# A change to a kernel

A Trainium2 kernel in raw Bass. Each change is traced through the code before it is run; then its result is given, and at the end why.

## The inputs

The reference program's inputs, by name, type and shape:

~~~text
x: float32 [64, 128, 128]
ctx_1024: float32 [64, 77, 128]
L0_attn_w_in: float32 [128, 128]
L0_attn_b_in: float32 [128]
L0_attn_conv_w: float32 [128, 128, 3]
L0_attn_conv_b: float32 [128]
L0_attn_A_log: float32 [128, 16]
L0_attn_D: float32 [128]
L0_attn_w_B: float32 [16, 128]
L0_attn_b_B: float32 [16]
L0_attn_w_C: float32 [16, 128]
L0_attn_b_C: float32 [16]
L0_attn_w_d1: float32 [8, 128]
L0_attn_b_d1: float32 [8]
L0_attn_w_d2: float32 [128, 8]
L0_attn_b_d2: float32 [128]
L0_attn_w_out: float32 [128, 128]
L0_attn_b_out: float32 [128]
L0_xattn_Wq: float32 [1024, 128]
L0_xattn_bq: float32 [1024]
L0_xattn_Wkv: float32 [2048, 128]
L0_xattn_bkv: float32 [2048]
L0_xattn_Wo: float32 [128, 1024]
L0_xattn_bo: float32 [128]
L0_ffn_w1: float32 [128, 512]
L0_ffn_b1: float32 [512]
L0_ffn_w2: float32 [512, 128]
L0_ffn_b2: float32 [128]
L1_attn_g1: float32 [128]
L1_attn_Wq: float32 [1024, 128]
L1_attn_Wkv: float32 [128, 128]
L1_attn_Wout: float32 [128, 1024]
L1_attn_g2: float32 [128]
L1_xattn_Wq: float32 [128, 128]
L1_xattn_bq: float32 [128]
L1_xattn_Wk: float32 [128, 128]
L1_xattn_bk: float32 [128]
L1_xattn_Wv: float32 [128, 128]
L1_xattn_bv: float32 [128]
L1_ffn_w1_w: float32 [512, 128]
L1_ffn_w1_s: float32 [512]
L1_ffn_w2_w: float32 [512, 128]
L1_ffn_w2_s: float32 [512]
L1_ffn_h1_w: float32 [512, 512]
L1_ffn_h1_s: float32 [512]
L1_ffn_h2_w: float32 [512, 512]
L1_ffn_h2_s: float32 [512]
L1_ffn_w3_w: float32 [128, 512]
L1_ffn_w3_s: float32 [128]
~~~

## The kernel

This version passes the check below. Parts that the changes do not touch are left out, as marked.

~~~python
from contextlib import ExitStack
import numpy as np
import concourse.bass as bass
# ... lines 4 to 9 stand in the diff
BATCH, SEQ, C, CTX = 64, 128, 128, 77
TOK, CTOK = BATCH * SEQ, BATCH * CTX
EPS = 1e-5
STATES, RANK = 16, 8
HEADS, DH = 16, 64
PAIRS = HEADS // 2
FF = 512
FC = FF // 128
class Track:
    def __init__(self, nc, ctx, name, steps):
        self.sem = ctx.enter_context(nc.semaphore(name))
        self.steps = steps.split()
        self.turn = 0
    def step(self, name):
        assert self.steps[self.turn] == name, (self.steps[self.turn], name)
        self.turn = (self.turn + 1) % len(self.steps)
        return self.sem, 1
    def at(self, name, r):
        return self.sem, len(self.steps) * r + self.steps.index(name) + 1
def begun(r):
    return not isinstance(r, int) or r >= 0
# ... lines 31 to 34 left out
    for sem, v in marks:
# ... lines 36 to 49 left out
    N = NB * SEQ
    SLOTS = STATES
    xres = S["x"]
    with ExitStack() as ctx:
        def sb(name, shape, dt=F32):
            return ctx.enter_context(nc.sbuf_tensor("a_" + name, shape, dt))
        def ps(name, shape=(128, 512), dt=F32):
            return ctx.enter_context(nc.psum_tensor("a_" + name, list(shape), dt))
        def tr(name, steps):
            return Track(nc, ctx, "a_" + name, steps)
        xf = sb("xf", [128, 2, N])
        xt = sb("xt", [128, 2, N])
# ... lines 62 to 82 left out
        t1 = sb("t1", [128, N])
        t2 = sb("t2", [128, N])
# ... lines 85 to 87 left out
        py = ps("py")
# ... lines 89 to 95 left out
        vf = tr("vf", "sum sub ssum norm csum csub cssum cz clip silu gate relu delta")
        sf = tr("sf", "sq lnv rstd h conv csq clnv crstd e1 ln1 sg1 e2 ln2 sg2 bc hi absz ez lz mid")
        pef = tr("pef", "mean var h conv bc z")
# ... lines 99 to 113 left out
        def unit(g, p, k, lag, main, tail):
            if k >= lag:
                return (g, p, k - lag, SLOTS * g + k - lag) if main else None
            return (g - 1, 1 - p, k - lag + SLOTS, SLOTS * g + k - lag) if tail else None
# ... lines 118 to 436 left out
        def ps(name):
            return ctx.enter_context(nc.psum_tensor("p_" + name, [128, 512], F32))
# ... lines 439 to 470 left out
                V.tensor_scalar(cs3[:], S["center"], W["s3"], None, ALU.mult).then_inc(*vmade.step("cs3"))
# ... lines 472 to 484 left out
def cross_phase(nc, S, W):
    NB = 2
    G = BATCH // NB
    N = NB * SEQ
    NC = NB * CTX
    QH = 4
    SLOTS = NB * HEADS // QH
    xres = S["x"]
    with ExitStack() as ctx:
        def sb(name, shape, dt=F32):
            return ctx.enter_context(nc.sbuf_tensor("b_" + name, shape, dt))
        def ps(name):
            return ctx.enter_context(nc.psum_tensor("b_" + name, [128, 512], F32))
        def tr(name, steps):
            return Track(nc, ctx, "b_" + name, steps)
        xf = sb("xf", [128, 2, N])
        cf = sb("cf", [128, 2, NC])
        xt = sb("xt", [128, 2, N])
# ... lines 503 to 508 left out
        inv = sb("inv", [128, 4, QH])
        e = sb("e", [128, 4, QH * CTX])
        pn = sb("pn", [128, 2, QH * CTX])
        pt_sb = sb("pt_sb", [CTX, 2, QH * SEQ])
        attn = sb("attn", [128, 2, PAIRS, N])
        t2 = sb("t2", [128, N])
        t3 = sb("t3", [128, N])
        pscore = [ps("pscore0"), ps("pscore1")]
        ptr = [ps("ptr0"), ps("ptr1")]
        pattn = ps("pattn")
# ... lines 519 to 530 left out
        pes = tr("pes", "s")
        pet = tr("pet", "t")
        pea = tr("pea", "a")
        vmax = tr("vmax", "max sub")
        vsum = tr("vsum", "sum inv")
# ... lines 536 to 539 left out
        peo = tr("peo", "out var")
        so = tr("so", "sq ln rstd")
        vo = tr("vo", "out")
# ... lines 543 to 546 left out
        def unit(g, p, k, lag, main, tail):
            if k >= lag:
                return (g, p, k - lag, SLOTS * g + k - lag) if main else None
            return (g - 1, 1 - p, k - lag + SLOTS, SLOTS * g + k - lag) if tail else None
        with nc.Block() as block:
# ... lines 552 to 581 left out
                def step(g, p, front, main, tail):
                    for k in range(SLOTS):
                        if u := unit(g, p, k, 1, main, tail):
                            _, _, j, r = u
                            pool.wait_ge(*vsum.at("inv", r))
                            if begun(r - 2):
                                pool.wait_ge(*pet.at("t", r - 2))
                            gp.tensor_tensor(heads(pn[:, j % 2, :], CTX), heads(e[:, j % 4, :], CTX),
                                             over(inv[:, j % 4, :], CTX), ALU.mult).then_inc(*pnt.step("n"))
# ... lines 591 to 727 left out
            def _(dve):
                V = nc.vector
                def step(g, p, front, main, tail):
                    q = 1 - p
                    for k in range(SLOTS):
# ... lines 733 to 746 left out
                        if u := unit(g, p, k, 0, main, tail):
                            _, _, j, r = u
                            dve.wait_ge(*pes.at("s", r))
                            scores = heads(pscore[j % 2][:, 0:QH * CTX], CTX)
# ... lines 751 to 756 left out
                        if front and k < 4:
                            r = 4 * (g + 1) + k
                            dve.wait_ge(*peq.at("q", r))
                            if begun(g - 1) and k == 0:
                                dve.wait_ge(*pes.at("s", SLOTS * g - 1))
                            V.tensor_tensor(qt[:, q, 2 * k:2 * k + 2, :], pproj[0][:].rearrange("p (i t) -> p i t", i=2),
                                            over(W["bq"][:, 2 * k:2 * k + 2], N), ALU.add).then_inc(*qcopy.step("q"))
                        if tail and k == 7:
                            dve.wait_ge(*so.at("rstd", g - 1))
                            if begun(g - 2):
                                dve.wait_ge(store, 16 * g - 16)
                            V.scalar_tensor_tensor(out=xo[:, q, :], in0=pout[:, 0:N], scalar=S["c_bo"][:, 0:1], in1=t3[:],
                                                   op0=ALU.add, op1=ALU.mult).then_inc(*vo.step("out"))
                drive(dve, G, step)
def gelu_phase(nc, S, W):
    NB = 4
# ... lines 773 to 779 stand in the diff
            return ctx.enter_context(nc.sbuf_tensor("c_" + name, shape, dt))
        def ps(name):
            return ctx.enter_context(nc.psum_tensor("c_" + name, [128, 512], F32))
        def tr(name, steps):
            return Track(nc, ctx, "c_" + name, steps)
        xf = sb("xf", [128, 2, N])
        xt = sb("xt", [128, 2, N])
        xo = sb("xo", [128, 2, N])
        hb = sb("hb", [128, 2, N])
# ... lines 789 to 797 stand in the diff
        t3 = sb("t3", [128, N])
        ph = [ps("ph0"), ps("ph1")]
# ... lines 800 to 821 stand in the diff
        def unit(g, k, lag, main, tail):
            if k >= lag:
                return (g, k - lag, FC * g + k - lag) if main else None
            return (g - 1, k - lag + FC, FC * g + k - lag) if tail else None
# ... lines 826 to 837 left out
        with nc.Block() as block:
            @block.sync
            def _(sp):
                def step(g, p, main, tail, late):
# ... lines 842 to 846 left out
                    if main and not (isinstance(g, int) and g + 1 >= G):
                        ahead = at_columns(sp, (g + 1) * N, N)
# ... lines 849 to 852 left out
                        sp.dma_start(xf[:, 1 - p, :], xres[:, ahead]).then_inc(load, 16)
                    if late:
                        done = at_columns(sp, (g - 2) * N, N)
                        sp.wait_ge(*vo.at("out", g - 2))
# ... lines 857 to 859 left out
                sp.wait_ge(store, 16 * G)
            @block.gpsimd
            def _(pool):
# ... lines 863 to 868 stand in the diff
                            if begun(r - 2):
# ... lines 870 to 880 stand in the diff
                mm = nc.tensor.matmul
                def step(g, p, main, tail, late):
                    for k in range(FC):
                        if u := unit(g, k, 0, main, tail):
                            _, j, r = u
# ... lines 886 to 892 stand in the diff
                            pe.wait_ge(*vsum.at("s", g - 2))
                            pe.wait_ge(vo.sem, g - 2) if begun(g - 3) else None
                            mm(pc[:], S["center"], t1[:], start=True, stop=True).then_inc(*peo.step("center"))
                        if late and k == 1:
                            pe.wait_ge(*so.at("sq", g - 2))
                            mm(pv[:], S["mean"], t2[:], start=True, stop=True).then_inc(*peo.step("var"))
                        if u := unit(g, k, 3, main, tail):
                            gu, j, r = u
# ... lines 901 to 907 stand in the diff
            @block.scalar
# ... lines 909 to 933 stand in the diff
                            A(t2[:], pc[:], ACT.Square).then_inc(*so.step("sq"))
                        if late and k == 2:
                            nc.scalar.preload_act_table_set("natural_log_exp_and_others")
                            act.wait_ge(*peo.at("var", g - 2))
                            A(t3[:], pv[:], ACT.Ln, bias=S["eps"]).then_inc(*so.step("ln"))
# ... lines 939 to 952 stand in the diff
                            _, j, r = u
                            dve.wait_ge(*padd.at("y", r))
                            V.tensor_scalar(y[:, j % 2, :], y[:, j % 2, :], FINE, FINE, ALU.add, ALU.subtract
# ... lines 956 to 994 stand in the diff
    G = BATCH // NB
    N = NB * SEQ
    SLOTS = 8
# ... lines 998 to 1004 stand in the diff
        def sb(name, shape, dt=F32):
            return ctx.enter_context(nc.sbuf_tensor("d_" + name, shape, dt))
        def ps(name, width=512):
            return ctx.enter_context(nc.psum_tensor("d_" + name, [128, width], F32))
        def tr(name, steps):
            return Track(nc, ctx, "d_" + name, steps)
        xf = sb("xf", [128, 2, N])
        xt = sb("xt", [128, 2, N])
        xo = sb("xo", [128, 2, N])
        xn = sb("xn", [128, N])
        u2 = sb("u2", [128, N])
        u3 = sb("u3", [128, N])
        sq = sb("sq", [128, 2, 2 * N])
        ln = sb("ln", [128, 2, 2 * N])
        kn = sb("kn", [128, 2, N])
# ... lines 1020 to 1023 left out
        shift = sb("shift", [128, 1])
        pr = sb("pr", [128, 2, 2, QP * SEQ])
        den = sb("den", [128, QP * SEQ])
        attn = sb("attn", [128, 2, PAIRS, N])
        t1 = sb("t1", [128, N])
        t2 = sb("t2", [128, N])
        t3 = sb("t3", [128, N])
        pscore = ps("pscore", 1024)
        pattn = ps("pattn")
        pden = ps("pden")
        pq = [ps("pq0"), ps("pq1")]
        pn = ps("pn")
        pm = ps("pm")
# ... lines 1037 to 1040 left out
        pef = tr("pef", "var v")
        sf = tr("sf", "sq ln rstd")
        vf = tr("vf", "xn v")
        pep = tr("pep", "p")
        pen = tr("pen", "n")
        sqt = tr("sqt", "sq")
        vmx = tr("vmx", "max")
        spt = tr("spt", "ln rstd")
        vpt = tr("vpt", "unit")
        pes = tr("pes", "s")
        ext = tr("ext", "e0 e1")
        gmt = tr("gmt", "m0 m1")
# ... lines 1053 to 1073 stand in the diff
                def step(g, p, front, main, tail):
                    q = 1 - p
                    if main:
                        here = at_columns(sp, g * N, N)
                        if begun(g - 1):
                            if begun(g - 2):
                                both = [(load_t, 16 * g), vo.at("sum", g - 2)]
# ... lines 1081 to 1083 left out
                        sp.dma_start(xt[:, p, :], xres[:, here]).then_inc(load_t, 16)
                    if front and not (isinstance(g, int) and g + 2 >= G):
                        ahead = at_columns(sp, (g + 2) * N, N)
# ... lines 1087 to 1099 left out
            def _(pool):
                gp = nc.gpsimd
# ... lines 1102 to 1108 left out
                def step(g, p, front, main, tail):
                    for j in range(UNITS):
                        if main:
                            r = UNITS * g + j
                            for odd in range(2):
                                pool.wait_ge(*ext.at(f"e{odd}", r))
                                half = pr[:, j % 2, odd, :].rearrange("p (i t) -> p i t", i=QP)
                                gp.tensor_tensor(half, half, keep[:].unsqueeze(1).to_broadcast([128, QP, SEQ]), ALU.mult
                                                 ).then_inc(*gmt.step(f"m{odd}"))
                drive(pool, G, step)
            @block.tensor
            def _(pe):
# ... lines 1121 to 1127 stand in the diff
                    for odd in range(2):
                        half = slice(64 * odd, 64 * odd + 64)
                        op = mm(pscore[:, 512 * odd:512 * (odd + 1)].rearrange("p (i t) -> p i t", i=QP),
                                kn[half, p, SEQ * b:SEQ * (b + 1)],
# ... lines 1132 to 1138 stand in the diff
                    if j == 0:
                        pe.wait_ge(*vf.at("v", g))
                    for bank, w in ((pattn, vv[:, p, b, :]), (pden, ones[:])):
                        for odd in range(2):
# ... lines 1143 to 1211 stand in the diff
                drive(pe, G, step)
            @block.scalar
            def _(act):
# ... lines 1215 to 1277 stand in the diff
                            A(t3[:], t3[:], ACT.Exp, scale=-0.5).then_inc(*so.step("rstd2"))
                drive(act, G, step)
            @block.vector
            def _(dve):
                V = nc.vector
                SC = V.scalar_tensor_tensor
# ... lines 1284 to 1328 stand in the diff
                            dve.wait_ge(*vo.at("norm", g - 1))
                            dve.wait_ge(load_t, 16 * g)
                            V.tensor_tensor(t1[:], t1[:], xt[:, q, :], ALU.add).then_inc(*vo.step("sum"))
                        if tail and k == 7:
# ... lines 1333 to 1335 left out
                            V.tensor_tensor(xo[:, q, :], pm[:, 0:N], t3[:], ALU.mult).then_inc(*vo.step("out"))
                drive(dve, G, step)
def single_phase(nc, S, W):
    NB = 4
    G = BATCH // NB
    N = NB * SEQ
    NC = NB * CTX
    xres = S["x"]
    with ExitStack() as ctx:
        def sb(name, shape, dt=F32):
            return ctx.enter_context(nc.sbuf_tensor("e_" + name, shape, dt))
        def ps(name):
            return ctx.enter_context(nc.psum_tensor("e_" + name, [128, 512], F32))
        def tr(name, steps):
            return Track(nc, ctx, "e_" + name, steps)
        xf = sb("xf", [128, 2, N])
        cf = sb("cf", [128, 2, NC])
        xt = sb("xt", [128, 2, N])
# ... lines 1354 to 1358 left out
        pn = sb("pn", [128, NC])
        pt_sb = sb("pt_sb", [CTX, 2, N])
        small = sb("small", [128, 3, NB])
        t2 = sb("t2", [128, N])
        t3 = sb("t3", [128, N])
        pq = ps("pq")
# ... lines 1365 to 1368 left out
        po = ps("po")
# ... lines 1370 to 1374 left out
        pef = tr("pef", "q k v")
        sf = tr("sf", "q k")
        vf = tr("vf", "v")
# ... lines 1378 to 1381 left out
        peo = tr("peo", "out var")
        so = tr("so", "sq ln rstd")
        vo = tr("vo", "out")
# ... lines 1385 to 1462 left out
                def step(g, p, front, main, tail):
                    if main:
                        pool.wait_ge(*vm.at("inv", g))
                        if begun(g - 1):
                            pool.wait_ge(*pem.at("t", g - 1))
                        nc.gpsimd.tensor_tensor(heads(pn[:]), heads(e[:]), over(small[:, 2, :]), ALU.mult
                                                ).then_inc(*gm.step("n"))
# ... lines 1470 to 1526 left out
    N = NB * SEQ
    SLOTS = 2 * FC
    xres = S["x"]
    with ExitStack() as ctx:
        def sb(name, shape, dt=F32):
            return ctx.enter_context(nc.sbuf_tensor("f_" + name, shape, dt))
        def ps(name):
            return ctx.enter_context(nc.psum_tensor("f_" + name, [128, 512], F32))
        def tr(name, steps):
            return Track(nc, ctx, "f_" + name, steps)
        xf = sb("xf", [128, 2, N])
        xt = sb("xt", [128, 2, N])
# ... lines 1539 to 1541 left out
        hb = sb("hb", [128, FC, N])
        hc = sb("hc", [128, FC, N])
        t2 = sb("t2", [128, N])
        t3 = sb("t3", [128, N])
        pab = [ps("pa"), ps("pb")]
        ph = [ps("ph0"), ps("ph1")]
        po = ps("po")
# ... lines 1549 to 1554 left out
        pef = tr("pef", "ab")
        sf = tr("sf", "tanh")
        vf = tr("vf", "half prod")
        pem = tr("pem", "h")
        sm = tr("sm", "gelu")
        peo = tr("peo", "out var")
        so = tr("so", "sq ln rstd")
        vo = tr("vo", "out")
# ... lines 1563 to 1689 left out
        po = ctx.enter_context(nc.psum_tensor("s_po", [128, 512], F32))
# ... lines 1691 to 1694 left out
        W = S["W"]
# ... lines 1696 to 1714 left out
                nc.tensor.matmul(po[:, 0:128], wo[:], S["center"][:], start=True, stop=True)
                nc.tensor.matmul(po[:, 128:129], S["center"][:], W["b_out"], start=True, stop=True
                                 ).then_inc(*made.step("p"))
# ... lines 1718 to 1754 left out
    at, out = 0, {}
# ... lines 1756 to 1762 left out
        def sb(name, shape, dt=F32):
            return ctx.enter_context(nc.sbuf_tensor(name, shape, dt))
        S, W = {}, {}
# ... lines 1766 to 1805 left out
    I = {k: _np.asarray(v) for k, v in inputs.items()}
# ... lines 1807 to 1836 left out
    center = one - f(1 / 128)
# ... lines 1838 to 1845 left out
    given, A = {}, {}
# ... lines 1847 to 1849 left out
        A[name] = nc.dram_tensor("in_" + name, a.shape, _mybir.dt.from_np(a.dtype), kind="ExternalInput").ap()
# ... lines 1851 to 1854 left out
~~~

## The check

Each version is built for the chip and then run in the instruction-level simulator with its race detector on. The run must end, and the outputs must be finite and agree with the reference within bounds. A version can fail by a data race, a semaphore race, a deadlock, NaN or inf, wrong values, a read of memory that it has not written, or a refusal by the build. The simulator fills memory that was never written with NaN and refuses most reads of bytes that still belong to an earlier tile.

## Change 1, to the kernel above

~~~diff
--- before.py
+++ after.py
@@ -4,6 +4,7 @@
 from concourse import mybir
 F32 = mybir.dt.float32
 BF16 = mybir.dt.bfloat16
+I32 = mybir.dt.int32
 ALU = mybir.AluOpType
 ACT = mybir.ActivationFunctionType
 AX = mybir.AxisListType.X
@@ -773,7 +774,7 @@
     G = BATCH // NB
     N = NB * SEQ
     FINE = 1.5 * 2 ** 23 / 256
-    KNOT = 1.5 * 2 ** 23 / 4
+    KNOTS = 64
     xres = S["x"]
     with ExitStack() as ctx:
         def sb(name, shape, dt=F32):
@@ -789,9 +790,10 @@
         left = sb("left", [128, 2, N])
         frac = sb("frac", [128, 4, N])
         gl = sb("gl", [128, 4, N])
-        gr = sb("gr", [128, 2, N])
+        rise = sb("rise", [128, 2, N])
         y = sb("y", [128, 2, N])
-        quarter = sb("quarter", [128, 1])
+        at_left = sb("at_left", [128, 1])
+        at_right = sb("at_right", [128, 1])
         ob = sb("ob", [128, N])
         t1 = sb("t1", [128, N])
         t2 = sb("t2", [128, N])
@@ -800,22 +802,21 @@
         po = [ps("po0"), ps("po1")]
         pc = ps("pc")
         pv = ps("pv")
+        pg = [ps("pg0"), ps("pg1")]
         load = ctx.enter_context(nc.semaphore("c_load"))
         load_t = ctx.enter_context(nc.semaphore("c_load_t"))
         store = ctx.enter_context(nc.semaphore("c_store"))
-        set_up = tr("set_up", "quarter")
+        set_up = tr("set_up", "left right")
         peh = tr("peh", "h")
-        hbt = tr("hbt", "hb")
         knots = tr("knots", "left right")
-        vfix = tr("vfix", "x left frac")
-        pdiff = tr("pdiff", "d")
-        vslope = tr("vslope", "t")
+        vfix = tr("vfix", "x left")
+        pfrac = tr("pfrac", "f")
+        vslope = tr("vslope", "d t")
         padd = tr("padd", "y")
         vround = tr("vround", "y")
         pe2 = tr("pe2", "o")
         so = tr("so", "sq ln rstd")
         vo = tr("vo", "out")
-        sobias = tr("sobias", "o")
         vobround = tr("vobround", "o")
         vsum = tr("vsum", "s")
         peo = tr("peo", "center var")
@@ -863,6 +864,13 @@
                 gp = nc.gpsimd
                 def step(g, p, main, tail, late):
                     for k in range(FC):
+                        if u := unit(g, k, 1, main, tail):
+                            _, j, r = u
+                            pool.wait_ge(*vfix.at("left", r))
+                            if begun(r - 4):
+                                pool.wait_ge(*padd.at("y", r - 4))
+                            gp.tensor_tensor(frac[:, j, :], hb[:, j % 2, :], left[:, j % 2, :], ALU.subtract
+                                             ).then_inc(*pfrac.step("f"))
                         if u := unit(g, k, 2, main, tail):
                             _, j, r = u
                             pool.wait_ge(*vslope.at("t", r))
@@ -870,11 +878,6 @@
                                 pool.wait_ge(*pe2.at("o", r - 2))
                             gp.tensor_tensor(y[:, j % 2, :], frac[:, j, :], gl[:, j, :], ALU.add
                                              ).then_inc(*padd.step("y"))
-                        if u := unit(g, k, 1, main, tail):
-                            _, j, r = u
-                            pool.wait_ge(*knots.at("right", r))
-                            gp.tensor_tensor(gr[:, j % 2, :], gr[:, j % 2, :], gl[:, j, :], ALU.subtract
-                                             ).then_inc(*pdiff.step("d"))
                 drive3(pool, step)
             @block.tensor
             def _(pe):
@@ -886,7 +889,7 @@
                             if j == 0:
                                 pe.wait_ge(load, 16 * g + 16)
                             if begun(r - 2):
-                                pe.wait_ge(*hbt.at("hb", r - 2))
+                                pe.wait_ge(*vfix.at("x", r - 2))
                             mm(ph[j % 2][:], W["w1"][:, 128 * j:128 * (j + 1)], xf[:, p, :], start=True, stop=True
                                ).then_inc(*peh.step("h"))
                         if late and k == 0:
@@ -901,7 +904,7 @@
                             pu = p if k >= 3 else 1 - p
                             pe.wait_ge(*vround.at("y", r))
                             if j == 0 and begun(gu - 2):
-                                pe.wait_ge(sobias.sem, gu - 1)
+                                pe.wait_ge(*vobround.at("o", gu - 2))
                             mm(po[pu][:], W["w2"][:, 128 * j:128 * (j + 1)], y[:, j % 2, :], start=j == 0,
                                stop=j == FC - 1).then_inc(*pe2.step("o"))
                 drive3(pe, step)
@@ -909,25 +912,18 @@
             def _(act):
                 A = nc.scalar.activation
                 nc.scalar.preload_act_table_set("gelu_and_others")
-                act.wait_ge(*set_up.at("quarter", 0))
+                act.wait_ge(*set_up.at("right", 0))
                 def step(g, p, main, tail, late):
                     for k in range(FC):
-                        if u := unit(g, k, 0, main, tail):
-                            _, j, r = u
-                            act.wait_ge(*peh.at("h", r))
-                            if begun(r - 2):
-                                act.wait_ge(*vfix.at("frac", r - 2))
-                            A(hb[:, j % 2, :], ph[j % 2][:], ACT.Identity, bias=W["b1"][:, j:j + 1]
-                              ).then_inc(*hbt.step("hb"))
                         if u := unit(g, k, 1, main, tail):
                             _, j, r = u
-                            act.wait_ge(*vfix.at("frac", r))
+                            act.wait_ge(*vfix.at("left", r))
                             if begun(r - 4):
                                 act.wait_ge(*padd.at("y", r - 4))
-                            A(gl[:, j, :], left[:, j % 2, :], ACT.Gelu).then_inc(*knots.step("left"))
+                            A(gl[:, j, :], left[:, j % 2, :], ACT.Gelu, bias=at_left[:]).then_inc(*knots.step("left"))
                             if begun(r - 2):
-                                act.wait_ge(*vslope.at("t", r - 2))
-                            A(gr[:, j % 2, :], left[:, j % 2, :], ACT.Gelu, bias=quarter[:]
+                                act.wait_ge(*vslope.at("d", r - 2))
+                            A(pg[j % 2][:], left[:, j % 2, :], ACT.Gelu, bias=at_right[:]
                               ).then_inc(*knots.step("right"))
                         if late and k == 0:
                             act.wait_ge(*peo.at("center", g - 2))
@@ -939,14 +935,12 @@
                             act.wait_ge(*so.at("ln", g - 2))
                             A(t3[:], t3[:], ACT.Exp, scale=-0.5).then_inc(*so.step("rstd"))
                             nc.scalar.preload_act_table_set("gelu_and_others")
-                        if tail and k == 3:
-                            act.wait_ge(*pe2.at("o", FC * g - 1))
-                            A(ob[:], po[1 - p][:], ACT.Identity, bias=W["b2"]).then_inc(*sobias.step("o"))
                 drive3(act, step)
             @block.vector
             def _(dve):
                 V = nc.vector
-                V.memset(quarter[:], 0.25).then_inc(*set_up.step("quarter"))
+                V.memset(at_left[:], -FINE).then_inc(*set_up.step("left"))
+                V.memset(at_right[:], 0.25 - FINE).then_inc(*set_up.step("right"))
                 def step(g, p, main, tail, late):
                     for k in range(FC):
                         if u := unit(g, k, 3, main, tail):
@@ -956,39 +950,41 @@
                                             ).then_inc(*vround.step("y"))
                         if u := unit(g, k, 2, main, tail):
                             _, j, r = u
-                            dve.wait_ge(*pdiff.at("d", r))
+                            dve.wait_ge(*knots.at("right", r))
+                            V.tensor_tensor(rise[:, j % 2, :], pg[j % 2][:], gl[:, j, :], ALU.subtract
+                                            ).then_inc(*vslope.step("d"))
+                            dve.wait_ge(*pfrac.at("f", r))
+                            dve.wait_ge(*vslope.at("d", r))
                             V.scalar_tensor_tensor(out=frac[:, j, :], in0=frac[:, j, :], scalar=4.0,
-                                                   in1=gr[:, j % 2, :], op0=ALU.mult, op1=ALU.mult
+                                                   in1=rise[:, j % 2, :], op0=ALU.mult, op1=ALU.mult
                                                    ).then_inc(*vslope.step("t"))
                         if u := unit(g, k, 0, main, tail):
                             _, j, r = u
-                            dve.wait_ge(*hbt.at("hb", r))
-                            V.tensor_scalar(hb[:, j % 2, :], hb[:, j % 2, :], FINE, FINE + 0.125, ALU.add, ALU.subtract
+                            dve.wait_ge(*peh.at("h", r))
+                            if begun(r - 2):
+                                dve.wait_ge(*pfrac.at("f", r - 2))
+                            V.tensor_scalar(hb[:, j % 2, :], ph[j % 2][:], W["b1"][:, j:j + 1], FINE, ALU.add, ALU.add
                                             ).then_inc(*vfix.step("x"))
                             dve.wait_ge(*vfix.at("x", r))
                             if begun(r - 2):
                                 dve.wait_ge(*knots.at("right", r - 2))
-                            V.tensor_scalar(left[:, j % 2, :], hb[:, j % 2, :], KNOT, KNOT, ALU.add, ALU.subtract
-                                            ).then_inc(*vfix.step("left"))
-                            if begun(r - 4):
-                                dve.wait_ge(*padd.at("y", r - 4))
-                            dve.wait_ge(*vfix.at("left", r))
-                            V.scalar_tensor_tensor(out=frac[:, j, :], in0=hb[:, j % 2, :], scalar=0.125,
-                                                   in1=left[:, j % 2, :], op0=ALU.add, op1=ALU.subtract
-                                                   ).then_inc(*vfix.step("frac"))
+                            V.tensor_scalar(left[:, j % 2, :].bitcast(I32), hb[:, j % 2, :].bitcast(I32), -KNOTS, None,
+                                            ALU.bitwise_and).then_inc(*vfix.step("left"))
                         if late and k == 3:
                             dve.wait_ge(*so.at("rstd", g - 2))
                             if begun(g - 3):
                                 dve.wait_ge(store, 16 * (g - 2))
                             V.tensor_tensor(xo[:, p, :], pc[:], t3[:], ALU.mult).then_inc(*vo.step("out"))
                         if tail and k == 3:
-                            dve.wait_ge(*sobias.at("o", g - 1))
-                            V.tensor_scalar(ob[:], ob[:], FINE, FINE, ALU.add, ALU.subtract).then_inc(*vobround.step("o"))
+                            dve.wait_ge(*pe2.at("o", FC * g - 1))
+                            V.tensor_scalar(ob[:], po[1 - p][:], W["b2"], FINE, ALU.add, ALU.add
+                                            ).then_inc(*vobround.step("o"))
                             dve.wait_ge(*vobround.at("o", g - 1))
                             dve.wait_ge(load_t, 16 * g)
                             if begun(g - 2):
                                 dve.wait_ge(*peo.at("center", g - 2))
-                            V.tensor_tensor(t1[:], ob[:], xt[:, 1 - p, :], ALU.add).then_inc(*vsum.step("s"))
+                            V.scalar_tensor_tensor(out=t1[:], in0=ob[:], scalar=FINE, in1=xt[:, 1 - p, :],
+                                                   op0=ALU.subtract, op1=ALU.add).then_inc(*vsum.step("s"))
                 drive3(dve, step)
 def causal_phase(nc, S, W):
     NB = 2
@@ -998,7 +994,6 @@
     UNITS = SLOTS // 2
     QP = PAIRS // 2
     PIECES = 1 + PAIRS // 2
-    LAG0 = 3
     SHIFT = 30
     xres = S["x"]
     with ExitStack() as ctx:
@@ -1053,21 +1048,26 @@
         pea = tr("pea", "a")
         sdt = tr("sdt", "ln inv")
         vat = tr("vat", "n")
-        peo = tr("peo", "out var center var2")
+        peo = tr("peo", "out0 out1 var center var2")
         so = tr("so", "sq ln rstd sq2 ln2 rstd2")
         vo = tr("vo", "norm sum out")
-        def unit(g, p, j, lag, main, tail):
-            if j >= lag:
-                return (g, p, j - lag, UNITS * g + j - lag) if main else None
-            return (g - 1, 1 - p, j - lag + UNITS, UNITS * g + j - lag) if tail else None
-        def piece(g, p, k, lag, front, main):
-            i = k - LAG0 - lag
-            if 0 <= i < PIECES:
-                return (g + 1, 1 - p, i, PIECES * (g + 1) + i) if front else None
-            i += SLOTS
-            if 0 <= i < PIECES:
-                return (g, p, i, PIECES * g + i) if main else None
-            return None
+        QUERY = {2: (1, 0), 3: (1, 1), 5: (1, 2), 7: (1, 3), 1: (0, 4)}
+        LENGTH = {3: (1, 0), 4: (1, 1), 6: (1, 2), 0: (0, 3), 2: (0, 4)}
+        UNIT = {4: (1, 0), 5: (1, 1), 7: (1, 2), 1: (0, 3), 3: (0, 4)}
+        def piece(table, g, p, k, front, main):
+            ahead, i = table.get(k, (0, -1))
+            if i < 0 or not (front if ahead else main):
+                return None
+            gu, pu = (g + 1, 1 - p) if ahead else (g, p)
+            return gu, pu, i, PIECES * gu + i, (pu + i) % 2
+        def scored(g, k, main):
+            return (k // 2, UNITS * g + k // 2) if main and k % 2 == 0 else None
+        def summed(g, p, k, main, tail):
+            if k % 2 == 0:
+                return None
+            if k == 1:
+                return (g - 1, 1 - p, UNITS - 1, UNITS * g - 1) if tail else None
+            return (g, p, (k - 3) // 2, UNITS * g + (k - 3) // 2) if main else None
         with nc.Block() as block:
             @block.sync
             def _(sp):
@@ -1121,7 +1121,7 @@
                 mm = nc.tensor.matmul
                 pe.wait_ge(*made.at("shift", 0))
                 def scores(g, p, j, r):
-                    b, hh = j // 2, j % 2
+                    hh, b = j // 2, j % 2
                     if begun(r - 1):
                         pe.wait_ge(*ext.at("e1", r - 1))
                     pe.wait_ge(*vpt.at("unit", PIECES * g + 2 + 2 * hh))
@@ -1132,7 +1132,7 @@
                                 qn[half, p, QP * hh:QP * (hh + 1), SEQ * b:SEQ * (b + 1)], start=True, stop=True)
                     op.then_inc(*pes.step("s"))
                 def weighted(g, p, j, r):
-                    b = j // 2
+                    b = j % 2
                     pe.wait_ge(*gmt.at("m1", r))
                     if begun(r - 1):
                         pe.wait_ge(*vat.at("n", r - 1))
@@ -1143,69 +1143,74 @@
                             op = mm(bank[64 * odd:64 * odd + 64, :], w, pr[:, j % 2, odd, :], start=True, stop=True,
                                     skip_group_check=True)
                     op.then_inc(*pea.step("a"))
+                def project(gu, pu, i, r, bank):
+                    if begun(r - 2):
+                        pe.wait_ge(*vpt.at("unit", r - 2))
+                    if i == 0:
+                        op = mm(pq[bank][:, 0:N], W["ak"], xn[:], start=True, stop=True)
+                    else:
+                        for j in range(2):
+                            c = 2 * (i - 1) + j
+                            op = mm(pq[bank][:, N * j:N * (j + 1)], W["aq"][:, 128 * c:128 * (c + 1)], xn[:],
+                                    start=True, stop=True)
+                    op.then_inc(*pep.step("p"))
+                def lengths(gu, pu, i, r, bank):
+                    pe.wait_ge(*sqt.at("sq", r))
+                    if i == 0:
+                        pe.wait_ge(*vf.at("v", gu))
+                    else:
+                        pe.wait_ge(*vmx.at("max", r - 1))
+                    w = N if i == 0 else 2 * N
+                    mm(pn[:, 0:w], S["pair"], sq[:, bank, 0:w], start=True, stop=True).then_inc(*pen.step("n"))
+                def output(g, q, first):
+                    for i in range(first, first + QP):
+                        op = mm(pm[:, 0:N], W["ao"][:, 128 * i:128 * (i + 1)], attn[:, q, i, :],
+                                start=i == 0, stop=i == PAIRS - 1, skip_group_check=True)
+                    op.then_inc(*peo.step("out0" if first == 0 else "out1"))
                 def step(g, p, front, main, tail):
                     q = 1 - p
                     for k in range(SLOTS):
-                        if k % 2 == 0:
-                            if u := unit(g, p, k // 2, 0, main, tail):
-                                scores(*u)
-                            if u := unit(g, p, k // 2, 1, main, tail):
-                                weighted(*u)
-                        if u := piece(g, p, k, 1, front, main):
-                            gu, pu, i, r = u
-                            pe.wait_ge(*sqt.at("sq", r))
-                            if i == 0:
-                                pe.wait_ge(*vf.at("v", gu))
-                            else:
-                                pe.wait_ge(*vmx.at("max", r - 1))
-                            w = N if i == 0 else 2 * N
-                            mm(pn[:, 0:w], S["pair"], sq[:, (k - 1) % 2, 0:w], start=True, stop=True
-                               ).then_inc(*pen.step("n"))
-                        if front and k == 1:
+                        if u := scored(g, k, main):
+                            scores(g, p, *u)
+                        if u := summed(g, p, k, main, tail):
+                            weighted(*u)
+                        if u := piece(LENGTH, g, p, k, front, main):
+                            lengths(*u)
+                        if front and k == 0:
                             pe.wait_ge(*sf.at("sq", g + 1))
                             if begun(g - 2):
+                                pe.wait_ge(*so.at("ln2", g - 2))
+                            mm(pm[:, N:2 * N], S["mean"], u2[:], start=True, stop=True).then_inc(*pef.step("var"))
+                        if tail and k == 0:
+                            pe.wait_ge(*vat.at("n", UNITS * (g - 1) + 1))
+                            if front:
+                                pe.wait_ge(*sf.at("ln", g + 1))
+                            if begun(g - 2):
                                 pe.wait_ge(*vo.at("out", g - 2))
-                            mm(pm[:, N:2 * N], S["mean"], u2[:], start=True, stop=True).then_inc(*pef.step("var"))
-                        if front and k == 3:
+                            output(g, q, 0)
+                        if tail and k == 2:
+                            pe.wait_ge(*vat.at("n", UNITS * g - 1))
+                            output(g, q, QP)
+                        if front and k == 2:
                             pe.wait_ge(*vf.at("xn", g + 1))
-                        if u := piece(g, p, k, 0, front, main):
-                            gu, pu, i, r = u
-                            if begun(r - 2):
-                                pe.wait_ge(*vpt.at("unit", r - 2))
-                            if i == 0:
-                                op = mm(pq[k % 2][:, 0:N], W["ak"], xn[:], start=True, stop=True)
-                            else:
-                                for j in range(2):
-                                    c = 2 * (i - 1) + j
-                                    op = mm(pq[k % 2][:, N * j:N * (j + 1)], W["aq"][:, 128 * c:128 * (c + 1)], xn[:],
-                                            start=True, stop=True)
-                            op.then_inc(*pep.step("p"))
-                        if front and k == 3:
+                        if u := piece(QUERY, g, p, k, front, main):
+                            project(*u)
+                        if front and k == 2:
                             if begun(g):
                                 pe.wait_ge(*vmx.at("max", PIECES * (g + 1) - 1))
                             for b in range(NB):
                                 op = mm(pn[:, DH * b:DH * (b + 1)], xn[:, SEQ * b:SEQ * (b + 1)], W["av"],
                                         start=True, stop=True, skip_group_check=True)
                             op.then_inc(*pef.step("v"))
-                        if tail and k == 2:
-                            pe.wait_ge(*vat.at("n", UNITS * g - 1))
-                            if front:
-                                pe.wait_ge(*sf.at("ln", g + 1))
-                            elif begun(g - 2):
-                                pe.wait_ge(*vo.at("out", g - 2))
-                            for i in range(PAIRS):
-                                op = mm(pm[:, 0:N], W["ao"][:, 128 * i:128 * (i + 1)], attn[:, q, i, :],
-                                        start=i == 0, stop=i == PAIRS - 1, skip_group_check=True)
-                            op.then_inc(*peo.step("out"))
                         if tail and k == 4:
                             pe.wait_ge(*so.at("sq", g - 1))
                             mm(pm[:, N:2 * N], S["mean"], t2[:], start=True, stop=True, skip_group_check=True
                                ).then_inc(*peo.step("var"))
-                        if tail and k == 6:
+                        if tail and k == 5:
                             pe.wait_ge(*vo.at("sum", g - 1))
                             mm(pm[:, 0:N], S["center"], t1[:], start=True, stop=True, skip_group_check=True
                                ).then_inc(*peo.step("center"))
-                        if tail and k == 7:
+                        if tail and k == 6:
                             pe.wait_ge(*so.at("sq2", g - 1))
                             mm(pm[:, N:2 * N], S["mean"], t2[:], start=True, stop=True, skip_group_check=True
                                ).then_inc(*peo.step("var2"))
@@ -1215,63 +1220,68 @@
                 A = nc.scalar.activation
                 nc.scalar.preload_act_table_set("natural_log_exp_and_others")
                 act.wait_ge(*made.at("shift", 0))
+                def squares(gu, pu, i, r, bank):
+                    w = N if i == 0 else 2 * N
+                    act.wait_ge(*pep.at("p", r))
+                    if begun(r - 2):
+                        act.wait_ge(*pen.at("n", r - 2))
+                    A(sq[:, bank, 0:w], pq[bank][:, 0:w], ACT.Square).then_inc(*sqt.step("sq"))
+                def roots(gu, pu, i, r, bank):
+                    w = N if i == 0 else 2 * N
+                    act.wait_ge(*vmx.at("max", r))
+                    s = ln[:, bank, 0:w]
+                    A(s, s, ACT.Ln, scale=float(2 ** SHIFT)).then_inc(*spt.step("ln"))
+                    act.wait_ge(*spt.at("ln", r))
+                    A(s, s, ACT.Exp, scale=-0.5, bias=shift[:]).then_inc(*spt.step("rstd"))
                 def step(g, p, front, main, tail):
                     q = 1 - p
                     for k in range(SLOTS):
+                        if k != 4:
+                            if u := piece(UNIT, g, p, k, front, main):
+                                roots(*u)
+                        if u := piece(LENGTH, g, p, k, front, main):
+                            squares(*u)
                         if front and k == 0:
                             act.wait_ge(load, 16 * g + 32)
                             if begun(g):
                                 act.wait_ge(*pef.at("var", g))
                             A(u2[:], xf[:, q, :], ACT.Square).then_inc(*sf.step("sq"))
-                        if k % 2 == 0:
-                            if u := unit(g, p, k // 2, 0, main, tail):
-                                _, _, j, r = u
-                                act.wait_ge(*pes.at("s", r))
-                                if begun(r - 2):
-                                    act.wait_ge(*pea.at("a", r - 2))
-                                for odd in range(2):
-                                    A(pr[:, j % 2, odd, :], pscore[:, 512 * odd:512 * (odd + 1)], ACT.Exp, scale=16.0
-                                      ).then_inc(*ext.step(f"e{odd}"))
-                            if u := unit(g, p, k // 2, 1, main, tail):
-                                _, _, j, r = u
-                                act.wait_ge(*pea.at("a", r))
-                                if begun(r - 1):
-                                    act.wait_ge(*vat.at("n", r - 1))
-                                A(den[:], pden[:], ACT.Ln).then_inc(*sdt.step("ln"))
-                                act.wait_ge(*sdt.at("ln", r))
-                                A(den[:], den[:], ACT.Exp, scale=-1.0).then_inc(*sdt.step("inv"))
                         if front and k == 1:
                             act.wait_ge(*pef.at("var", g + 1))
                             A(u3[:], pm[:, N:2 * N], ACT.Ln, bias=S["eps"]).then_inc(*sf.step("ln"))
                             act.wait_ge(*sf.at("ln", g + 1))
                             A(u3[:], u3[:], ACT.Exp, scale=-0.5).then_inc(*sf.step("rstd"))
-                        if u := piece(g, p, k, 0, front, main):
-                            gu, pu, i, r = u
-                            w = N if i == 0 else 2 * N
-                            act.wait_ge(*pep.at("p", r))
+                        if tail and k == 3:
+                            act.wait_ge(*peo.at("out1", g - 1))
+                            A(t2[:], pm[:, 0:N], ACT.Square).then_inc(*so.step("sq"))
+                        if u := scored(g, k, main):
+                            j, r = u
+                            act.wait_ge(*pes.at("s", r))
                             if begun(r - 2):
-                                act.wait_ge(*pen.at("n", r - 2))
-                            A(sq[:, k % 2, 0:w], pq[k % 2][:, 0:w], ACT.Square).then_inc(*sqt.step("sq"))
-                        if u := piece(g, p, k, 1, front, main):
-                            gu, pu, i, r = u
-                            w = N if i == 0 else 2 * N
-                            act.wait_ge(*vmx.at("max", r))
-                            s = ln[:, (k - 1) % 2, 0:w]
-                            A(s, s, ACT.Ln, scale=float(2 ** SHIFT)).then_inc(*spt.step("ln"))
-                            act.wait_ge(*spt.at("ln", r))
-                            A(s, s, ACT.Exp, scale=-0.5, bias=shift[:]).then_inc(*spt.step("rstd"))
-                        if tail and k == 3:
-                            act.wait_ge(*peo.at("out", g - 1))
-                            A(t2[:], pm[:, 0:N], ACT.Square).then_inc(*so.step("sq"))
-                        if tail and k == 5:
+                                act.wait_ge(*pea.at("a", r - 2))
+                            for odd in range(2):
+                                A(pr[:, j % 2, odd, :], pscore[:, 512 * odd:512 * (odd + 1)], ACT.Exp, scale=16.0
+                                  ).then_inc(*ext.step(f"e{odd}"))
+                        if u := summed(g, p, k, main, tail):
+                            _, _, j, r = u
+                            act.wait_ge(*pea.at("a", r))
+                            if begun(r - 1):
+                                act.wait_ge(*vat.at("n", r - 1))
+                            A(den[:], pden[:], ACT.Ln).then_inc(*sdt.step("ln"))
+                            act.wait_ge(*sdt.at("ln", r))
+                            A(den[:], den[:], ACT.Exp, scale=-1.0).then_inc(*sdt.step("inv"))
+                        if k == 4:
+                            if u := piece(UNIT, g, p, k, front, main):
+                                roots(*u)
+                        if tail and k == 4:
                             act.wait_ge(*peo.at("var", g - 1))
                             A(t3[:], pm[:, N:2 * N], ACT.Ln, bias=S["eps"]).then_inc(*so.step("ln"))
                             act.wait_ge(*so.at("ln", g - 1))
                             A(t3[:], t3[:], ACT.Exp, scale=-0.5).then_inc(*so.step("rstd"))
-                        if tail and k == 6:
+                        if tail and k == 5:
                             act.wait_ge(*peo.at("center", g - 1))
                             A(t2[:], pm[:, 0:N], ACT.Square).then_inc(*so.step("sq2"))
-                        if tail and k == 7:
+                        if tail and k == 6:
                             act.wait_ge(*peo.at("var2", g - 1))
                             A(t3[:], pm[:, N:2 * N], ACT.Ln, bias=S["eps"]).then_inc(*so.step("ln2"))
                             act.wait_ge(*so.at("ln2", g - 1))
@@ -1284,45 +1294,43 @@
                 def step(g, p, front, main, tail):
                     q = 1 - p
                     for k in range(SLOTS):
-                        if u := piece(g, p, k, 2, front, main):
-                            gu, pu, i, r = u
+                        if u := piece(UNIT, g, p, k, front, main):
+                            gu, pu, i, r, bank = u
                             dve.wait_ge(*spt.at("rstd", r))
                             if i == 0:
-                                V.tensor_tensor(kn[:, pu, :], pq[(k - 2) % 2][:, 0:N], ln[:, (k - 2) % 2, 0:N],
+                                V.tensor_tensor(kn[:, pu, :], pq[bank][:, 0:N], ln[:, bank, 0:N],
                                                 ALU.mult).then_inc(*vpt.step("unit"))
                             else:
                                 V.tensor_tensor(qn[:, pu, 2 * (i - 1):2 * i, :].rearrange("p i t -> p (i t)"),
-                                                pq[(k - 2) % 2][:], ln[:, (k - 2) % 2, :], ALU.mult
-                                                ).then_inc(*vpt.step("unit"))
-                        if u := piece(g, p, k, 1, front, main):
-                            gu, pu, i, r = u
-                            w = N if i == 0 else 2 * N
-                            low = 1e-24 if i == 0 else 1e-24 / 256
-                            dve.wait_ge(*pen.at("n", r))
-                            V.tensor_scalar(ln[:, (k - 1) % 2, 0:w], pn[:, 0:w], low, None, ALU.max
-                                            ).then_inc(*vmx.step("max"))
+                                                pq[bank][:], ln[:, bank, :], ALU.mult).then_inc(*vpt.step("unit"))
                         if front and k == 2:
                             dve.wait_ge(*sf.at("rstd", g + 1))
                             if begun(g):
                                 dve.wait_ge(*pep.at("p", PIECES * (g + 1) - 1))
                             SC(out=xn[:], in0=xf[:, q, :], scalar=W["g1"], in1=u3[:], op0=ALU.mult, op1=ALU.mult
                                ).then_inc(*vf.step("xn"))
-                        if k % 2 == 1:
-                            if u := unit(g, p, k // 2, 1, main, tail):
-                                gu, pu, j, r = u
-                                b, hh = j // 2, j % 2
-                                dve.wait_ge(*sdt.at("inv", r))
-                                V.tensor_tensor(attn[:, pu, QP * hh:QP * (hh + 1), SEQ * b:SEQ * (b + 1)],
-                                                pattn[:].rearrange("p (i t) -> p i t", i=QP),
-                                                den[:].rearrange("p (i t) -> p i t", i=QP), ALU.mult
-                                                ).then_inc(*vat.step("n"))
                         if front and k == 3:
                             dve.wait_ge(*pef.at("v", g + 1))
                             if begun(g - 1):
                                 dve.wait_ge(*pea.at("a", UNITS * g - 1))
                             V.tensor_copy(vv[:, q, :, :], pn[:, 0:NB * DH].rearrange("p (b d) -> p b d", b=NB)
                                           ).then_inc(*vf.step("v"))
-                        if tail and k == 5:
+                        if u := piece(LENGTH, g, p, k, front, main):
+                            gu, pu, i, r, bank = u
+                            w = N if i == 0 else 2 * N
+                            low = 1e-24 if i == 0 else 1e-24 / 256
+                            dve.wait_ge(*pen.at("n", r))
+                            V.tensor_scalar(ln[:, bank, 0:w], pn[:, 0:w], low, None, ALU.max
+                                            ).then_inc(*vmx.step("max"))
+                        if u := summed(g, p, k, main, tail):
+                            gu, pu, j, r = u
+                            hh, b = j // 2, j % 2
+                            dve.wait_ge(*sdt.at("inv", r))
+                            V.tensor_tensor(attn[:, pu, QP * hh:QP * (hh + 1), SEQ * b:SEQ * (b + 1)],
+                                            pattn[:].rearrange("p (i t) -> p i t", i=QP),
+                                            den[:].rearrange("p (i t) -> p i t", i=QP), ALU.mult
+                                            ).then_inc(*vat.step("n"))
+                        if tail and k == 4:
                             dve.wait_ge(*so.at("rstd", g - 1))
                             SC(out=t1[:], in0=pm[:, 0:N], scalar=W["g2"], in1=t3[:], op0=ALU.mult, op1=ALU.mult
                                ).then_inc(*vo.step("norm"))
~~~

### Trace

1. Hunks in order.
- `I32`; `KNOT` becomes `KNOTS = 64`.
- gelu: `rise`, `at_left`, `at_right`, PSUM `pg0/pg1`; tracks `pfrac`, `vslope "d t"`, `vfix "x left"`; `hbt`, `pdiff`, `sobias` go.
- gelu pool: `frac = hb - left` replaces the `gr` subtraction.
- gelu PE: `ph` reuse waits on `vfix x`, `po` reuse on `vobround`.
- gelu ACT: both Identity ops go; Gelu with biases into `gl` and `pg`.
- gelu DVE: `rise`, bias-add from PSUM, `bitwise_and`, `ob` from `po`.
- causal: `peo "out0 out1 ..."`; tables QUERY/LENGTH/UNIT, `scored`, `summed`, bank `(pu + i) % 2`.
- causal PE: `hh, b` swapped; `output` split over k=0 and k=2; var at k=0; center k=5, var2 k=6.
- causal ACT and DVE: steps moved to new k.

2. Gelu space and operands. PSUM: ph 2, po 2, pc, pv, pg 2 = 8 banks of 2 KiB, exactly 16 KiB. `rise` reads one PSUM input; pool touches only SBUF; the AND has int32 on both sides. FINE = 49152, ulp 2^-8; clearing 6 bits floors to 0.25, and FINE/0.25 is whole. `-FINE` and `0.25 - FINE` are exact. The interpolation `gl + 4*frac*rise` is preserved. How the builder encodes `-64` for `bitwise_and` is not printed.

3. Gelu reuse. `hb` r: `pfrac f r-2`. `left` r: `knots right r-2`, plus `pfrac r-2` already waited on DVE. `frac` r: `vfix left r` and `padd y r-4`, which follows `t(r-4)`. `pg` r: `vslope d r-2`. `rise` r overwrites what `t(r-2)` read; DVE at the previous k waited `padd y(r-2)`, which waited `t(r-2)`. `ob` write: preceded by `vsum s(g-2)` → center → `so rstd(g-2)` at late k==3. `po`: `vobround o(gu-2)`. Pool order per k is f(m-1), then y(m-2); DVE at m needs padd(m-3), pfrac(m-2), knots(m-2), all from slot m-1. The gelu phase closes without a cycle.

4. Causal constants. NB=2, N=256, SLOTS=8, UNITS=4, QP=4, PIECES=5. `pm` is one 512-column bank: `pm[:, 0:N]` and `pm[:, N:2N]` share it on all 128 partitions. `scores` waits `vpt unit 5g+2+2hh`: j=0,1 need piece 2 (UNIT k=7 of step g-1), j=2,3 need piece 4 (k=3), scored at k=4 and k=6. Bank for piece r equals (gu+i)%2 = r%2 when p=g%2, so consecutive pieces alternate and the `r-2` waits match.

5. PE order at k=0 of a middle step g: scores(4g); lengths(piece g,3); var(g+1) into `pm[N:2N]`; then waits `vat n 4(g-1)+1`, `sf ln g+1`, `vo out g-2`; `output(g,q,0)`. At k=1: weighted(4g-1), project(g,4). `sf ln(g+1)` is ACT's k=1 instruction. Does ACT reach it without PE's k=1 work?

6. ACT k=0: squares(g,3) waits `pep p 5g+3` (k=7 of the previous step) and `pen n 5g+1`; `u2` square; Exp of scores(4g), waiting `pes s 4g` and `pea a 4g-2` (weighted at k=7 of g-1). ACT k=1 first: roots(g,3) waits `vmx max 5g+3`; DVE k=0 computes it after `pen n 5g+3`, which PE issued before var. Then `sf ln` waits `pef var g+1`. All precede `output`; ACT's summed at k=1 comes after `sf ln`. lengths(g,3) waits `vmx max 5g+2`, DVE k=6 of the previous step. No cycle here.

7. k=1 to 3. project(g,4) waits `vpt unit 5g+2` (k=7 earlier). PE k=2: scores(4g+1) needs `ext e1 4g`; lengths(g,4) needs `sqt sq 5g+4` from ACT k=2; `output` second half needs `vat n 4g-1` (DVE k=1); `vf xn g+1` (DVE k=2, after `sf rstd`, `pep p 5g+4`); project(g+1,0) needs `unit 5g+3` (k=1); the v matmuls need `vmx max 5g+4`, DVE k=2 after xn, dependent on lengths(g,4), already issued. PE k=3: lengths(g+1,0) needs `vf v g+1`; DVE k=3 first does UNIT(g,4), needing roots(g,4) at the head of ACT k=3, needing `vmx 5g+4`. project(g+1,1) needs `unit 5g+4`. Resolved.

8. k=4 to 7. ACT k=4: squares(g+1,1), Exp, roots(g+1,0), Ln of var. PE center at k=5 waits `vo sum g-1`; `sum` prints after `norm` under the same k==4 branch. var2 at k=6, `vo out` at DVE k=7. Track orders: `peo` out0,out1,var,center,var2; `so` sq,ln,rstd,sq2,ln2,rstd2; `sf` sq,ln,rstd; `vo` norm,sum,out; `vpt`, `vmx`, `spt` in rising r. The asserts in `Track.step` hold.

9. Accumulation split. out0 starts the group at k=0 after var(g+1), since it waits `sf ln`. No other matmul writes `pm` before out1 at k=2, so the bits survive. out0 reads pairs 0-3 (hh=0, j=0,1), closed by `vat n 4(g-1)+1`.

10. The moved var matmul. The removed block waited `vo.at("out", g - 2)` before writing `pm[:, N:2N]`; the new one waits only `sf sq g+1` and `so ln2 g-2`. DVE at k=7 of step g-1 runs `xo = pm[:, 0:N] * t3` as `vo out g-2`, reading the same bank. Is var(g+1) ordered after that read? Take g=2. PE waits before var: scores(8): `ext e1 7`, `vpt unit 12`; lengths r=13: `sqt sq 13`, `vmx max 12`. Unit 12 is the first DVE instruction at k=7 of step 1; `vmx 12` is DVE k=6; `vo out 0` is the last DVE instruction of k=7. ACT's chain: `sq 13` waits `pep 13`, `pen 11`; the `u2` square waits `load` at 96 and `pef var 2`. ACT's k=7 work waits `pea`, `vat n 5`, all ahead of `vo out 0` in DVE order. The `load` DMA for group 3 is issued in step 1; its waits stand in left-out lines 1087-1099, while the printed `xt` load waits on `vo sum g-2` only. Nothing printed orders var(3) after `vo out 0`; the wait on `vo out g-2` now sits after var, before `output`.

11. Timing. DVE at k=7 does unit 12, then `attn` for r=6 after `sdt inv 6` (two 512-wide ACTIVATEs after weighted), then `xo`. ACT then runs squares(13) and the `u2` square, and PE issues var: close to the DVE read, with no semaphore between. The Trainium skill, "PSUM — Partial Sum Buffer", states that a TensorE write and a VectorE access on one bank × quadrant collide even at disjoint columns, and that PSUM must be guarded by bank. The write to columns 256-511 and the read of columns 0-255 form such an unordered pair from g=2 on.

12. Other moves. `ln[bank]` written by `vmx r` at LENGTH follows `unit r-2` on DVE: r=(g+1,1) at k=4 vs unit(g,4) k=3; r=(g,4) at k=2 vs k=7; `pen n r` follows project r, which waited `unit r-2`. ACT's read of `pq` (squares) precedes DVE's through pen, vmx, spt. `pn` v write waits `vmx 5g+4`, which follows lengths(g,4). `t3` rewrite at k=4 follows out0's `vo out g-2` wait. These close.

13. Weighing. No deadlock, space fault or value fault turned up in the printed lines. The main open item is step 10: the PE write to bank `pm` unordered against DVE's `vo out` read of the same bank, present on every middle step from g=2 on. The forecast is a data race reported as a PSUM bank conflict; a pass remains possible if the left-out `load` waits happen to order it.

Verdict before the run: it fails with a data race (chance of passing: 30 in 100).

### Result

The version failed with a data race.

~~~text
PsumBankConflict: PSUM bank conflict (core 0): PE WRITE(d_pm) and the earlier DVE READ(d_pm) both use PSUM bank 7, partitions 0-31, and nothing orders them: the earlier instruction is DVE instruction #2653 and engine PE is only synchronized with DVE instructions through #2651.
Prior Instruction I-10756 : DVE TensorTensor wait:S[d_so]>=6 out=[dt.float32@d_xo_set:[[512, 128], [1, 256]]] in=[dt.float32@d_pm_set:[[512, 128], [1, 256]], dt.float32@d_t3_set:[[256, 128], [1, 256]]] op=AluOpType.mult  update:S[d_vo]++1
Current Instruction I-9442 :  PE Matmult wait:S[d_so]>=R[PE_tmp_9439] out=[dt.float32@d_pm_set+256:[[512, 128], [1, 256]]] in=[dt.float32@d_u2_set:[[256, 128], [1, 256]], dt.float32@consts_set+128:[[896, 128], [1, 128]]] start_tensor_calc=True stop_tensor_calc=True tile_size=(128, 128) tile_position=(0, 0)  update:S[d_pef]++1
~~~

## Trying a fix

Step 10 found it. In the message, PE's write to d_pm+256 is `var` and DVE #2653 is the `xo` read in bank 7; PE is synchronized only through #2651. The `ln2` wait must become `vo.at("out", g - 2)`, whose own `S[d_so]>=6` already covers `ln2`.

~~~diff
--- before.py
+++ after.py
@@ -1180,5 +1180,5 @@
                             pe.wait_ge(*sf.at("sq", g + 1))
                             if begun(g - 2):
-                                pe.wait_ge(*so.at("ln2", g - 2))
+                                pe.wait_ge(*vo.at("out", g - 2))
                             mm(pm[:, N:2 * N], S["mean"], u2[:], start=True, stop=True).then_inc(*pef.step("var"))
                         if tail and k == 0:
~~~

The new wait orders `var` after the `xo` read, and after ACT's `ln2` read through `rstd2`. The main risk is deadlock, but `vo out` needs only PE work up to k=7 of step g-1, and `output` waits on the same mark at k=0. No count or space changes. A value fault hidden until now remains possible, chiefly in the gelu `bitwise_and`. Chance of passing: 88 in 100.

The patched version passed the check.

The run confirms that waiting for `vo out` before `var` removes the reported conflict, and that neither a deadlock nor the feared gelu value fault appears in the simulator; the patched version was not run on a chip. The patch cures the fault: `var` keeps its new place at k=0 and can no longer run before or during the `xo` read. The forecast's "needs only PE work" rests partly on left-out lines 1333-1335.

## Why change 1 failed

Before the change, `pe.wait_ge(*vo.at("out", g - 2))` stood ahead of the var matmul; `so.at("ln2", g - 2)` reaches ScalarE's last read of the bank, but not VectorE's later `xo` read. By the Trainium skill, "PSUM — Partial Sum Buffer", two engines on one bank × quadrant collide even at disjoint columns. Where they overlap in time, a chip would be harmed too, with status 1004 and likely wrong values in `xo` (not run).

The trace in hindsight. Step 10 decided it: it listed PE's waits before the var matmul at g=2 and found none reaching `vo out 0`; step 11 supplied the bank rule.

Step 10 has two false details, neither affecting the finding. "waits `load` at 96" is wrong: `16 * g + 32` gives 64 at g=2. "waits on `vo sum g-2` only" is wrong: `both` also holds `(load_t, 16 * g)`.

The result settles step 13's doubt: the left-out `load` waits do not order the pair. Step 4's p=g%2 rested on the left-out `drive`. Step 2's open question on `-64` is settled for the simulator, since the patched version keeps that `bitwise_and` and passed.

To carry over. When an access to a shared PSUM bank is moved or its wait is replaced, list the last access by every other engine to the same bank and partition quadrants, whatever its columns, and check that a wait reaches each one, directly or through other waits. A wait on the reader of the same columns does not by itself cover another engine's read of other columns.
